# A change to a kernel

A Trainium2 kernel in raw Bass. Each change is traced through the code before it is run; then its result is given, and at the end why.

## The inputs

From the reference program:

~~~python
kernel_name = 'mk_gnn_ffn_d2_gnn_r8_d787f3'
~~~

The reference program's inputs, by name, type and shape:

~~~text
x: float32 [6250, 256]
src: int32 [106250]
dst: int32 [106250]
edge_weight: float32 [106250]
L0_ffn_Wr: float32 [256, 8]
L0_ffn_br: float32 [8]
L0_ffn_ln_g: float32 [8, 256]
L0_ffn_ln_b: float32 [8, 256]
L0_ffn_W1: float32 [8, 256, 1024]
L0_ffn_b1: float32 [8, 1024]
L0_ffn_W2: float32 [8, 1024, 256]
L0_ffn_b2: float32 [8, 256]
L1_gnn_W1: float32 [256, 256]
L1_gnn_b1: float32 [256]
L1_gnn_W2: float32 [256, 256]
L1_gnn_b2: float32 [256]
L1_gnn_gamma: float32 [256]
L1_gnn_beta: float32 [256]
L1_ffn_attention_mask: float32 [8, 1, 1, 512]
L1_ffn_wr: float32 [256, 1]
L1_ffn_br: float32 [1]
L1_ffn_w1: float32 [256, 1024]
L1_ffn_b1: float32 [1024]
L1_ffn_w2: float32 [1024, 256]
L1_ffn_b2: float32 [256]
~~~

## The kernel

This version passes the check below. Parts that the changes do not touch are left out, as marked.

~~~python
import itertools
from contextlib import ExitStack
import concourse.bass as bass
from concourse import mybir
P = 128
ALU = mybir.AluOpType
ACT = mybir.ActivationFunctionType
F32 = mybir.dt.float32
BF16 = mybir.dt.bfloat16
I32 = mybir.dt.int32
I16 = mybir.dt.int16
AX = mybir.AxisListType
# ... lines 13 to 34 left out
def gnn_program(nc, x, src, dst, edge_weight, Wr, br, ln_g, ln_b, W1, b1, W2, b2,
                gW1, gb1, gW2, gb2, gamma, beta, fwr, fbr, fw1, fb1, fw2, fb2, out):
    N, D = x.shape
    E = src.shape[0]
    NE, H = W1.shape[0], W1.shape[2]
    T = -(-N // P)
    LAST = N - (T - 1) * P
    KC = D // P
    HC = H // P
    NBLK = -(-E // P)
# ... lines 45 to 48 left out
    NI = -(-(NBLK + T - 1) // U) * U
    ROUNDS = NI // U
    assert U == 16
    NIT = -(-NI // P)
# ... lines 53 to 74 left out
    assert CH * NCH == T
    PP = 2 * P
    NT = 2 * ((2 * N - NE) // PP + NE)
    KSEL = max(1, N // 2) - 1
    PAIRS_ = -(-T // 2)
    FPAD = T * P + 2 * P
    with ExitStack() as ctx:
# ... lines 82 to 87 left out
        raw = dram("edges_as_given", [NBLK, 3, P], I32)
        rec = dram("edge_blocks", [NBLK, 3, P], I32)
# ... lines 90 to 95 left out
        WORK = 6700
        SMALL = 2536
        reg_a = sb("reg_a", [P, NE * KC * H])
        reg_b = sb("reg_b", [P, NE * HC * D])
        tables = sb("tables", [P, 4096 + 2048])
        work = sb("work", [P, WORK])
        small = sb("small", [P, SMALL])
        IOTA = sb("iota", [P, P])
        IDENT = sb("ident", [P, P])
# ... lines 105 to 108 left out
        WRS = sb("wrs", [P, KC, NE])
        B2B = sb("b2_rows", [P, NE * D])
        BRB = sb("brb", [P, NE + 1])
        rows = sb("rows", [1, NIP + 2 * NPR + NI + NI // 4 + NB4 + T], I16)
        etab = sb("etab", [1, NT + 4], I32)
        slot_t = sb("slot_t", [P, 3 * (NT + 2)])
        XACCf = reg_a[:, 0:T * (D + 1)]
        XACC = XACCf.rearrange("p (t d) -> p t d", d=D + 1)
        X = XACC[:, :, 0:D]
        W1B = [reg_a[:, k * KC * H:(k + 1) * KC * H].rearrange("p (c h) -> p c h", c=KC) for k in range(2)]
# ... lines 119 to 121 left out
        ACC = ACCf.rearrange("p (t d) -> p t d", d=D + 1)
        w2s = reg_b[:, :].rearrange("p (e c d) -> p e c d", e=NE, c=HC)
        w2ff = reg_b[:, :]
        recs = reg_b[:, T * D:T * D + NIT * 3 * P].bitcast(I32).rearrange("p (k a j) -> p k a j", k=NIT, a=3)
# ... lines 126 to 128 left out
        CD = work[:, 0:NIP]
        DREL = tables[:, 0:NIP]
        WT = tables[:, NIP:2 * NIP]
        SRCI = tables[:, 2 * NIP:3 * NIP].bitcast(I32)
# ... lines 133 to 136 left out
        assert 5 * NIP + NPR + 32 + 8 * T <= 6144
        RC2 = tables[:, NIP:3 * NIP].rearrange("p (k a j) -> p k a j", k=NIT, a=2)
        RC2I = tables[:, NIP:3 * NIP].bitcast(I32).rearrange("p (k a j) -> p k a j", k=NIT, a=2)
        fw1s = tables[:, 4096:4096 + KC * H].rearrange("p (c h) -> p c h", c=KC)
# ... lines 141 to 143 left out
        assert (HC - HC5) * D <= NIP
# ... lines 145 to 149 left out
        assert NIP <= 2 * NPR
        def carve(start, *sizes):
            views, at = [], start
            for n in sizes:
                views.append(work[:, at:at + n])
                at += n
            assert at <= WORK
# ... lines 157 to 159 left out
        DSTR, SRCR, PADR = DSTR.bitcast(I32), SRCR.bitcast(I32), PADR.bitcast(I32)
# ... lines 161 to 168 left out
        assert T * (D + 1) + (OHR + 8) * P <= NE * KC * H and OHR % 4 == 0 and NI % 4 == 0
        G, BOH8 = carve(0, UM * W, 2 * 246)
        G = G.rearrange("p (u w) -> p u w", w=W)
        GCf = work[:, 0:UC * (D + 1)]
        GC = GCf.rearrange("p (u w) -> p u w", w=D + 1)
        GC2 = work[:, 0:U2 * D].rearrange("p (u w) -> p u w", w=D)
# ... lines 175 to 180 stand in the diff
        OHT = ta[:, 0:8 * P].rearrange("p (s n) -> p s n", n=P)
        ROWB = ta[:, 8 * P:16 * P].bitcast(BF16).rearrange("p (k n) -> p k n", k=2)
        RANKS = ta[:, 16 * P:16 * P + 8 * T].rearrange("p (j t) -> p j t", t=T)
        RD = ta[:, 24 * P:24 * P + NIT * P // 2].bitcast(BF16).rearrange("p (k j) -> p k j", j=P)
# ... lines 185 to 189 left out
        assert at + 246 + 2 * 196 <= 6144
        assert 24 * P + NIT * P // 2 <= NE * KC * H - T * (D + 1) and 24 * P + 8 * T <= NE * KC * H - T * (D + 1)
# ... lines 192 to 195 left out
        BLKF, BLKT = reg_b[0:1, at:at + NIP], reg_b[0:1, at + NIP:at + 2 * NIP].bitcast(I32)
        assert at + 2 * NIP <= NE * HC * D
        SOHS = ta[:, 16 * P + 8 * T:24 * P + 8 * T].rearrange("p (k s n) -> p k s n", k=2, n=P)
        SOHA = work[:, 0:8 * P].rearrange("p (k s n) -> p k s n", k=2, n=P)
        DISTA = work[:, 8 * P:16 * P].rearrange("p (k s n) -> p k s n", k=2, n=P)
        SROW = ta[:, 8 * P:8 * P + NIT * P].bitcast(I32).rearrange("p (k j) -> p k j", j=P)
        SROWF = ta[:, 0:NIT * P].rearrange("p (k j) -> p k j", j=P)
        BSRC = tables[:, 3 * NIP:4 * NIP].bitcast(I32)
        DGQ = reg_b[:, T * D:T * D + 3 * P].rearrange("p (k n) -> p k n", n=P)
        QG = [reg_b[:, T * D + k * QW:T * D + (k + 1) * QW] for k in range(3)] + [B2B[:, 0:QW]]
        QG += [work[:, 16 * P + k * QW:16 * P + (k + 1) * QW] for k in range(4)]
        assert 16 * P + 4 * QW <= WORK
        QG = [q_.rearrange("p (b w) -> p b w", w=W) for q_ in QG]
        assert T * D + 3 * QW <= NE * HC * D and QW <= NE * D
        XR, XT, ZB = carve(0, 2 * CH * D, 2 * D, 2 * D)
        XR = XR.rearrange("p (s t d) -> p s t d", s=2, d=D)
        XT = XT.rearrange("p (s c n) -> p s c n", s=2, c=KC)
        ZB = ZB.rearrange("p (s d) -> p s d", s=2)
        TE = T * NE
        LG, PR, EQ, OHB, TOT, INC, TI = carve(0, TE, TE, TE, 2 * TE, 2 * TE, 2 * TE, 4 * T)
        A_OH = work[:, 0:8 * P]
        at = 9 * TE + 4 * T
        B_OH, C_OH = work[:, at:at + 16 * NT], work[:, at + 16 * NT:at + 24 * NT]
        assert 8 * P <= 3 * TE and at + 24 * NT <= WORK
# ... lines 220 to 224 left out
        PR3, EQ3, LG3 = (a_.rearrange("p (t e) -> p t e", e=NE) for a_ in (PR, EQ, LG))
        OH1, OH2 = (OHB[:, k * TE:(k + 1) * TE].rearrange("p (t e) -> p t e", e=NE) for k in range(2))
        EXC, PA = TOT[:, 0:TE], TOT[:, TE:2 * TE].rearrange("p (t e) -> p t e", e=NE)
        HILO = TI[:, 0:4 * T].rearrange("p (h s t) -> p h s t", h=2, s=2)
        TII = EQ[:, 0:4 * T].bitcast(I32).rearrange("p (h s t) -> p h s t", h=2, s=2)
        HTB, GX, XE, YO, HS = carve(0, HC * PP, 2 * D, KC * PP, 4 * D, D)
        HT = [h_.rearrange("p (c n) -> p c n", c=HC) for h_ in (HTB, tables[:, 4096:4096 + HC * PP])]
        GX = GX.rearrange("p (h d) -> p h d", h=2)
        XE = XE.rearrange("p (c n) -> p c n", c=KC)
        YO = YO.rearrange("p (b h d) -> p b h d", b=2, h=2)
        tb = reg_b[:, T * (D + 1):]
        GW1 = tb[:, 0:KC * D].rearrange("p (c d) -> p c d", c=KC)
        GB1B, GAMB, BETB, FB2B, FWRB, GFB, DUMP = (tb[:, (KC + k) * D:(KC + k + 1) * D] for k in range(7))
        GB2X = tb[:, (KC + 7) * D:(KC + 8) * D + 1]
        GW2X = tb[:, (KC + 8) * D + 1:(KC + 8) * D + 1 + KC * (D + 1)].rearrange("p (c d) -> p c d", c=KC)
        assert T * (D + 1) + (KC + 8) * D + 1 + KC * (D + 1) <= NE * HC * D
        FBR = BRB[:, NE:NE + 1]
        gate_t, gidx_t, sidx_t = (slot_t[:, k * (NT + 2):(k + 1) * (NT + 2)] for k in range(3))
        gidx_t, sidx_t = gidx_t.bitcast(I32), sidx_t.bitcast(I32)
# ... lines 244 to 248 left out
        PIDX = sm(32).bitcast(I32)
# ... lines 250 to 255 left out
        ZERO = sm(2 * NT)
# ... lines 257 to 259 left out
        DO, DI, T1 = sm(T), sm(T), sm(T)
# ... lines 261 to 264 left out
        ST, STI, BLF, ENF, NB49, INCL, OFF, KK, DK, TJ = (sm(T + 1) for _ in range(10))
        BSEL, KSL, ATB, ATK, ATC = (sm(NIT) for _ in range(5))
        BLKI = sm(NIT).bitcast(I32)
        STI = STI.bitcast(I32)
        VAL = sm(T)
        WV = sm(T)
        HITS = EQ[:, 0:7 * T].rearrange("p (k t) -> p k t", t=T)
# ... lines 272 to 278 stand in the diff
        CNTS = sm(7)
        BITS, SOME = CNT[:, 0:77].bitcast(I32).rearrange("p (r k) -> p r k", k=7), START1[:, 0:T]
        MINUS_G, MINUS_F = sm(1), sm(1)
        EDGE = sm(3).bitcast(I32)
        EF, EI = sm(4), sm(3).bitcast(I32)
        DISORDER = sm(1).bitcast(I32)
        assert taken[0] <= SMALL, taken[0]
        ps = [ctx.enter_context(nc.psum_tensor(f"bank{k}", [P, 512], F32)) for k in range(8)]
        sems = {}
        def z(name):
            if name not in sems:
                sems[name] = ctx.enter_context(nc.semaphore(name))
            return sems[name]
# ... lines 292 to 311 left out
        def rows_out(k, before, n=None):
            each = (NCH + 1 - k) // 2
            return z(f"rows_out{k}"), 16 * (before * each + (each if n is None else n))
        assert EC % 2 == 0
# ... lines 316 to 351 left out
        MOE_STEPS = NT // 2
        SEARCH = [(28, 3), (25, 3), (22, 3), (19, 3), (16, 3), (13, 3), (10, 3), (7, 3), (4, 3), (1, 3), (0, 1)]
        MOE = dict(tag="moe", tiles=NT, tiles_before=0, bias=4 * NE, gelu=ACT.Gelu, table=xn2_t, target=x2_t)
        TILES_BEFORE = dict(rt=0, c1=T, c2=2 * T)
        AHEAD = 3
        assert AHEAD < UC // 4
        def gathered(tag, g):
            each = [16 * min(4, NBLK - 4 * k) for k in range(NB4)]
            return sum(each[g % (UC // 4):g + 1:UC // 4])
        for_tiles = [(2 * j, min(2, T - 2 * j)) for j in range(PAIRS_)]
        READY = [NI if 2 * j + 2 > T - 1 else (2 * j + 2) * (NBLK + T - 1) // (T - 1) for j in range(PAIRS_)]
        assert T % 2 == 1 and NBLK + T - 1 <= NI
# ... lines 364 to 376 stand in the diff
            return RC2[:, i // P, 0, i % P:i % P + 1]
        def source_rank(i):
            return RC2I[:, i // P, 1, i % P:i % P + 1]
        def gathered2(g):
            first = sum(16 * min(4, NBLK - 4 * k) for k in range(NB4) if k % (UC // 4) == g % (U2 // 4))
            return z(f"conv_in{g % (U2 // 4)}"), first + 64 * (g // (U2 // 4) + 1)
        def expert(engine, j):
            return nc.values_load_multi_w_load_instructions(
                etab[0:1, bass.ds(j, 1)], engines=[engine], min_val=0, max_val=NE - 1,
                skip_runtime_bounds_check_because=IN_RANGE)[1][0]
        def per_node(a_, n=NE):
# ... lines 388 to 404 left out
        def _(sp):
# ... lines 406 to 411 left out
            for c in range(NCH):
                n = CH - (c == NCH - 1)
                sp.dma_start(X[:, c * CH:c * CH + n, :], nodes(x, c, n)).then_inc(z(f"x_in{c}"), 16)
            sp.dma_start(X[0:LAST, T - 1, :], x[(T - 1) * P:N, :]).then_inc(z(f"x_in{NCH - 1}"), 16)
            full = (NBLK - 1) * P
            for a, arr in enumerate((dst, src, edge_weight.bitcast(I32))):
# ... lines 418 to 431 left out
            sp.dma_start(BRB[:, 0:NE], row1(br, NE)).then_inc(z("par_in"), 16)
# ... lines 433 to 455 left out
            sp.dma_start(B2B[:], row1(b2.rearrange("e d -> (e d)"), NE * D)).then_inc(z("b2_in"), 16)
            for c in range(NCH + 3):
                if c < NCH:
                    sp.wait_ge(z("s_add"), NPR)
                    sp.dma_start(nodes(x2_t, c), X[:, c * CH:(c + 1) * CH, :]).then_inc(z("x1_out"), 16)
                if c >= 3:
                    sp.wait_ge(*norms("ln1", "norm", c - 2))
                    sp.dma_start(nodes(xn2_t, c - 3), ACC[:, (c - 3) * CH:(c - 2) * CH, 0:D]
                                 ).then_inc(z(f"rows_out{(c - 3) % 2}"), 16)
            sp.dma_start(x2_t[T * P:FPAD, :].rearrange("(k p) d -> p k d", p=P), X[:, 0:2, :]).then_inc(z("x1_out"), 16)
# ... lines 466 to 470 left out
            for e in range(NE):
                sp.dma_start(w2s[:, e, :, :], W2[e].rearrange("(c p) d -> p c d", p=P)).then_inc(z("w2_in"), 16)
            sp.wait_ge(z("experts_set"), 1)
            for j in range(NT // 2):
# ... lines 475 to 479 left out
            for k in range(2):
                sp.wait_ge(z(f"net_added{k}"), 16 * (NT // 2))
            for c in range(NCH):
                sp.dma_start(X[:, c * CH:(c + 1) * CH, :], nodes(x2_t, c)).then_inc(z(f"x_in{c}"), 16)
            for to, a in ((GW1, gW1), (GW2X[:, :, 0:D], gW2)):
# ... lines 485 to 494 left out
            def reloads():
                for r in range(T):
                    v = table_offsets(SP_, ROW_P[:, r:r + 1], T - 1)
                    sp.dma_start(X[:, r, :], x2_t[bass.ds(v[0] * P, P), :]).then_inc(z(f"x_in{r // CH}"), 16)
# ... lines 499 to 517 left out
            for r in range(0, T - 1, 2):
                v = table_offsets(SP_, ROW_P[:, r:r + 1], T - 2)
                sp.wait_ge(z("sum_set"), r + 1)
                sp.dma_start(out[bass.ds(v[0] * P, P), :], X[:, r, :]).then_inc(z("sum_out"), 16)
            sp.wait_ge(z("sum_set"), T)
            sp.dma_start(out[(T - 1) * P:N, :], X[0:LAST, T - 1, :]).then_inc(z("sum_out"), 16)
# ... lines 524 to 526 left out
            for k in range(2):
                sp.wait_ge(z(f"net_added{k}"), 16 * (NT // 2))
        @block.gpsimd
        def _(pool):
            g = nc.gpsimd
            ok = dict(allow_small_or_imprecise_dtypes=True)
            g.iota(IOTA[:], [[1, P]], base=0, channel_multiplier=0, **ok).then_inc(z("const"), 1)
# ... lines 534 to 537 left out
            g.memset(IDENT[:], 0.0).then_inc(z("const"), 1)
# ... lines 539 to 630 left out
            for k in range(2):
                pool.wait_ge(z(f"net_added{k}"), 16 * (NT // 2))
            pool.wait_ge(z("net_mm2"), NT)
# ... lines 634 to 643 left out
        def _(act):
# ... lines 645 to 664 left out
            for chunks, stds in ((range(0, LN_A), range(0, LN_B)), (range(LN_A, NCH), range(LN_B, NCH))):
                for c in stds:
                    ln_std("ln0", c)
                for c in chunks:
                    ln_apply("ln0", c, lambda i: X[:, c * CH + i, :], lambda i: XN[:, c * CH + i, :])
# ... lines 670 to 679 left out
            for q in range(EARLY, NQ):
                if by_act(q):
                    k, user = q // 2 % 2, hots_user(q)
                    act.wait_ge(z("s_rel"), q + 1)
                    for b_ in range(4):
                        ins = a.activation(DISTA[:, k, b_, :], IOTA[:], ACT.Abs, bias=relative(q)[:, b_:b_ + 1],
# ... lines 686 to 713 left out
            def evacuate(tag, t):
# ... lines 715 to 717 left out
                a.copy(XT[:, t % 2, :, :].rearrange("p c n -> p (c n)"), ps[t % 2][:, 0:D]).then_inc(z("tile_xt"), 1)
            inv_root("do", DI)
            for c in range(NCH + 1):
                if c < NCH:
                    ln_std("ln1", c, 0, True)
                if c >= 1:
                    ln_apply("ln1", c - 1, lambda i: X[:, (c - 1) * CH + i, :], lambda i: ACC[:, (c - 1) * CH + i, 0:D], 0,
# ... lines 725 to 731 left out
            scale_onehots("moe", NT, 2 * T)
            network(**MOE)
            for c in range(NCH + 1):
                if c < NCH:
                    ln_std("ln3", c)
                if c >= 1:
                    if c >= 3:
                        act.wait_ge(*rows_out((c - 1) % 2, 1, (c - 1) // 2))
                    ln_apply("ln3", c - 1, lambda i: X[:, (c - 1) * CH + i, :], lambda i: XR[:, (c - 1) % 2, i, :])
            def target_hots(tag):
                def distances(i):
                    if i >= 8:
                        act.wait_ge(z("conv_oh"), i - 4)
                    for k in range(i, i + 4):
                        ins = a.activation(DIST[:, k % 8, :], IOTA[:], ACT.Abs, bias=DREL[:, k:k + 1], scale=-1.0)
# ... lines 747 to 760 left out
            for t in range(T):
# ... lines 762 to 764 left out
                act.wait_ge(z("lin1"), t + 1)
                if c >= 2 and t % CH == 0:
                    act.wait_ge(*rows_out(c % 2, 2, c // 2))
                a.activation(XR[:, c % 2, t % CH, :], ZB[:, t % 2, :], ACT.Relu, scale=DO[:, t:t + 1]
                             ).then_inc(z("relu1"), 1)
# ... lines 770 to 778 stand in the diff
                a.activation(SQ[:, s_, r:r + n], MV[:, s_, r:r + n, 1], ACT.Sqrt, bias=EPSC
                             ).then_inc(z(f"norm_std_{which}"), 1)
            def normed5(j):
                r, n = for_tiles[j]
                act.wait_ge(z("norm_scale_a"), 3 * NCH + j + 1)
                for t in range(r, r + n):
                    ins = a.activation(ACC[:, t, 0:D], ACC[:, t, 0:D], ACT.Identity, bias=NB[:, 0, t:t + 1],
                                       scale=RS[:, 0, t:t + 1])
                ins.then_inc(z("norm_norm_a"), 1)
            def normed4(j):
                r, n = for_tiles[j]
                act.wait_ge(z("norm_scale_b"), j + 1)
                for t in range(r, r + n):
                    a.activation(ACC[:, t, 0:D], X[:, t, :], ACT.Identity, bias=NB[:, 1, t:t + 1], scale=RS[:, 1, t:t + 1])
                for t in range(r, r + n):
                    ins = a.activation(X[:, t, :], X[:, t, :], ACT.Identity, bias=NB[:, 1, t:t + 1], scale=RS1[:, t:t + 1])
                ins.then_inc(z("norm_norm_b"), 1)
            def inputs2(j):
                n = for_tiles[j][1]
                act.wait_ge(z("net_tr"), MOE_STEPS + j + 1)
                act.wait_ge(z("net_mm1"), (MOE_STEPS + j) * HC)
                a.copy(XE2[:, :, 0:n * P], ps[bank_f(j)[0]][:, 0:KC * PP].rearrange("p (c n) -> p c n", c=KC)[:, :, 0:n * P]
                       ).then_inc(z("net_xe"), 1)
            def gelu2(j, k0):
                n = for_tiles[j][1]
                if j:
                    act.wait_ge(z("net_mm2"), NT + j)
                act.wait_ge(z("net_mm1"), (MOE_STEPS + j) * HC + k0 + 2)
                for k in (k0, k0 + 1):
                    a.activation(HT2[:, k, 0:n * P], bank_u(j, k0)[:, k % 2 * PP:k % 2 * PP + n * P], ACT.Gelu_apprx_tanh,
                                 bias=PT[:, 4 * NE + NE * HC + k:4 * NE + NE * HC + k + 1]).then_inc(z("net_gelu"), 1)
            def distances2(i):
                if i >= 8:
                    act.wait_ge(z("conv_oh"), NI + i - 4)
                for k in range(i, i + 4):
                    ins = a.activation(DIST[:, k % 8, :], IOTA[:], ACT.Abs, bias=in_rank(k), scale=-1.0)
# ... lines 815 to 817 left out
            for i in range(0, END + 16, 4):
# ... lines 819 to 826 left out
                for p_ in range(i - 15, i - 11):
# ... lines 828 to 835 left out
                    for j in due(AT_NORM4, p_):
                        normed4(j)
                    for j in due(AT_XE, p_):
                        if j < TAIL_J:
                            inputs2(j)
                    for h, at in enumerate(AT_GELU):
                        for j in due(at, p_):
                            if j < TAIL_J:
                                gelu2(j, 2 * h)
            for j in range(TAIL_J, PAIRS_):
# ... lines 846 to 848 left out
            for r in range(1, T - 1, 2):
                v = table_offsets(ACT_, ROW_P[:, r:r + 1], T - 2)
                act.wait_ge(z("sum_set"), r + 1)
                act.dma_start(out[bass.ds(v[0] * P, P), :], X[:, r, :]).then_inc(z("sum_out"), 16)
        @block.vector
        def _(v):
# ... lines 855 to 869 left out
            def ln_scale(tag, c, s=0, extra=None, twice=False, plus_one=None):
# ... lines 871 to 875 left out
                if twice:
                    step(v.tensor_scalar(VAR2[:, w_], MV[:, s, w_, 1], 1.0 + EPS, EPS * EPS, ALU.mult, ALU.add))
                    newton(r, T1[:, 0:CH], VAR2[:, w_], 0.0)
                else:
                    newton(r, T1[:, 0:CH], MV[:, s, w_, 1], EPS)
# ... lines 881 to 885 left out
            v.memset(X[96:P, T - 1, :], 0.0)
# ... lines 887 to 904 left out
            v.tensor_scalar(SGN, IOTA[:, 1:T], -0.5, None, ALU.add).then_inc(z("small_set"), 1)
# ... lines 906 to 1072 left out
            HI = DG.rearrange("p k n -> p (k n)").bitcast(I32)
# ... lines 1074 to 1087 left out
            def tile_hots(n):
                step(v.tensor_tensor(BOH8[n % 2][:, 0:8, :], per_column(IOTA[:, 0:T], 8), in_columns(SB[:, 8 * n:8 * n + 8], T),
# ... lines 1090 to 1101 left out
            def targets(n):
# ... lines 1103 to 1116 left out
                step(v.tensor_reduce(POS, RANKS, AX.X, ALU.add))
                v.tensor_tensor(PIDX[:, n % 4 * 8:n % 4 * 8 + 8], POS, OUT_OF[:, 8 * n:8 * n + 8], ALU.add
                                ).then_inc(z("m_idx"), 1)
            def sources(n):
                u0 = 8 * n % UM
                if 8 * n >= UM:
                    for u in range(u0, u0 + 8, 4):
                        v.wait_ge(z(f"ring_dma{u // 4}"), 64 * (8 * n // UM))
# ... lines 1125 to 1131 stand in the diff
                    v.tensor_tensor(DGQ[:, 0:g_, :], per_column(IDENT[:], g_), in_columns(attr, P), ALU.mult
                                    ).then_inc(z("pair_diag"), 1)
                for k in range(0, NIT, 3):
                    w_ = min(3, NIT - k)
                    diagonal(ATK[:, k:k + w_])
                    yield True
# ... lines 1138 to 1149 left out
                step(v.tensor_scalar(ENDS[:, 0:P], IOTA[:], 4.0, 3.0, ALU.mult, ALU.add))
                step(v.tensor_scalar(ENDS[:, P:NB4], IOTA[:, 0:NB4 - P], 4.0, 4.0 * P + 3.0, ALU.mult, ALU.add))
                v.tensor_tensor(CMPB, in_columns(ATK[:, 0:NIT], NB4), per_column(ENDS, NIT), ALU.is_le
                                ).then_inc(z("pair_diag"), 1)
                yield True
# ... lines 1155 to 1157 left out
                for part, (st, nblk, q0) in enumerate(((START1, NBA, 0), (START2, NBB, QUADS[0]))):
                    groups, n = GROUPS[part], 2 * QUADS[part]
                    for _ in attributes(st, nblk, J14, groups, True):
                        yield False
# ... lines 1162 to 1164 left out
                    for attr, to, scale in ((ATB, ROW_SA[:, w_], float(D + 1)), (ATK, ROW_SB[:, w_], 1.0),
                                            (ATC, CSP[:, w_], 1.0)):
                        diagonal(attr[:, 0:groups])
                        yield True
                        v.wait_ge(z("pair_row"), r + 1)
                        step(v.tensor_scalar(to, ps[6 + r % 2][0:to.shape[0], 0:n], scale, None, ALU.mult))
                        r += 1
                    v.engine_nop().then_inc(z("table_set"), 1)
# ... lines 1173 to 1182 stand in the diff
                flat = DGQ.rearrange("p k n -> p (k n)")
                step(v.tensor_scalar(flat[:, 0:T], PERM, COL3[:, 1:2], None, ALU.mult))
                step(v.tensor_scalar(flat[:, T:2 * T], PERM, COL3[:, 2:3], None, ALU.mult))
                v.tensor_scalar(flat[:, 2 * T:3 * T], PERM, PCOL, None, ALU.mult).then_inc(z("pair_diag"), 1)
                yield True
                v.wait_ge(z("pair_row"), r + 1)
                bank = ps[6 + r % 2]
                step(v.tensor_copy(NB49[:, 0:T], bank[:, 0:T]))
# ... lines 1191 to 1193 left out
                yield False
                step(v.tensor_copy(ROW_P, TILER[0:1, :]))
                own(TILER, TILEC)
                step(v.tensor_scalar(LESS, TILER, TILEC, None, ALU.is_gt))
                for _ in offsets(NBLK, J7, NIT):
                    yield False
                step(v.tensor_scalar(BLKI, ATK, 3.0, None, ALU.mult))
                step(v.tensor_scalar(BLKS, ATK, 3.0, 1.0, ALU.mult, ALU.add))
# ... lines 1202 to 1214 left out
            def s_onehots(q):
# ... lines 1216 to 1219 left out
                v.tensor_tensor(hots(q), per_column(IOTA[:], 4),
# ... lines 1221 to 1248 left out
            for n in range(NB8):
# ... lines 1250 to 1255 left out
                if n >= 2:
                    assert next(side, False) == (n in ROW_AT)
# ... lines 1258 to 1274 left out
            def inv_root(tag, r, y):
# ... lines 1276 to 1278 left out
                newton(r, T1, y, 0.0)
            def invert(tag, tiles, steps, value):
                low, high = (HILO[:, k, :, :].rearrange("p s t -> p (s t)") for k in (1, 0))
                for n in range(0, steps, 4):
# ... lines 1283 to 1285 left out
                    v.tensor_tensor(C_OH[:, k:k + m, 0:tiles], per_column(IOTA[:, 0:tiles], m), in_columns(high[:, n:n + m], tiles),
                                    ALU.is_equal).then_inc(z("inv_oh"), m)
                    v.tensor_tensor(A_OH[:, k:k + m, :], per_column(IOTA[:], m), in_columns(low[:, n:n + m], P), ALU.is_equal)
# ... lines 1289 to 1309 left out
            def network(tag, tiles, tiles_before, **_):
# ... lines 1311 to 1324 left out
                def result(j, e):
                    b_ = B2B[:, bass.ds(e * D, D)] if experts else FB2B
                    for h in range(2):
# ... lines 1328 to 1331 left out
                        v.tensor_tensor(YO[:, j % 2, h, :], ps[5 + n % 3][:, 0:D], b_, ALU.add).then_inc(z("net_y"), 1)
                        v.wait_ge(z("net_y"), n + 1)
# ... lines 1334 to 1403 left out
            v.tensor_tensor(DG, per_column(IDENT[:], NIT), in_columns(ATB, P), ALU.mult).then_inc(z("pair_diag"), 1)
# ... lines 1405 to 1407 left out
            l3 = ps[2][:, 0:TE].rearrange("p (t e) -> p t e", e=NE)
            step(v.tensor_tensor(LG3, l3, per_node(RS1), ALU.mult))
            step(v.tensor_tensor(LG3, LG3, per_column(BRB[:, 0:NE], T), ALU.add))
            step(v.tensor_reduce(RM, LG3, AX.X, ALU.max))
            step(v.tensor_tensor(LG3, LG3, per_node(RM), ALU.subtract))
            v.engine_nop().then_inc(z("logits_set"), 1)
            v.tensor_scalar(DESC, IOTA[:, 0:NE], -1.0, float(NE), ALU.mult, ALU.add)
# ... lines 1415 to 1419 left out
            step(v.tensor_reduce(RM, PR3, AX.X, ALU.add))
            step(v.reciprocal(RM, RM))
            step(v.tensor_tensor(PR3, PR3, per_node(RM), ALU.mult))
            def largest(oh, m):
                step(v.tensor_reduce(m, PR3, AX.X, ALU.max))
                step(v.tensor_tensor(EQ3, PR3, per_node(m), ALU.is_equal))
                step(v.tensor_tensor(EQ3, EQ3, per_column(DESC, T), ALU.mult))
                step(v.tensor_reduce(RM, EQ3, AX.X, ALU.max))
# ... lines 1428 to 1447 left out
            step(v.tensor_copy(EXC.rearrange(et, e=NE), ps[1][:, 0:TE].rearrange("p (t e) -> p e t", e=NE)))
# ... lines 1449 to 1451 left out
            end, start = INC[:, 0:TE].rearrange(et, e=NE)[:, :, T - 1], EXC.rearrange(et, e=NE)[:, :, 0]
# ... lines 1453 to 1457 left out
            step(v.tensor_tensor_scan(TOFF, ONES[:, 0:NE], TLN, 0.0, ALU.mult, ALU.add))
            step(v.tensor_tensor(TOFF, TOFF, TLN, ALU.subtract))
            step(v.scalar_tensor_tensor(PB, TOFF, float(PP), start, ALU.mult, ALU.subtract))
            r3 = ps[0][:, 0:TE].rearrange("p (t e) -> p t e", e=NE)
            step(v.tensor_tensor(PA, r3, EXC.rearrange("p (e t) -> p t e", e=NE), ALU.add))
            step(v.tensor_tensor(PA, PA, per_column(PB, T), ALU.add))
            for k, oh in enumerate((OH1, OH2)):
                step(v.tensor_tensor(oh, oh, PA, ALU.mult))
                step(v.tensor_reduce(PK[:, k, :], oh, AX.X, ALU.add))
# ... lines 1467 to 1469 left out
            step(v.tensor_scalar(IDT, IOTA[:, 0:T], float(P), PCOL, ALU.mult, ALU.add))
            step(v.tensor_scalar(IDT, IDT, 1.0, None, ALU.add))
            places(PK, 2)
            ef = work[:, 0:NT // 2]
            step(v.tensor_scalar(ef, IOTA[:, 0:NT // 2], TOFF[:, 1:2], None, ALU.is_ge))
            for e in range(2, NE):
                step(v.scalar_tensor_tensor(ef, IOTA[:, 0:NT // 2], TOFF[:, e:e + 1], ef, ALU.is_ge, ALU.add))
            step(v.tensor_copy(etab[0:1, 0:NT // 2], ef[0:1, :]))
            v.engine_nop().then_inc(z("experts_set"), 1)
            invert("moe", NT, 2 * T, GT.rearrange("p s t -> p (s t)"))
            v.wait_ge(z("b2_in"), 16)
            network(**MOE)
            for c in range(NCH + 1):
                if c < NCH:
                    v.wait_ge(z(f"x_in{c}"), 16 * (2 + (c == NCH - 1)))
                    ln_stats("ln3", c, lambda i: X[:, c * CH + i, :])
                if c >= 1:
                    ln_scale("ln3", c - 1, extra=DO)
# ... lines 1488 to 1494 left out
            step(v.tensor_scalar(RM, ACC[:, :, D], 1.0, None, ALU.max))
            inv_root("di", DI, RM)
            v.wait_ge(z("tail_in"), 8 * 16)
            v.wait_ge(*norms("ln3", "norm", NCH))
            def product(tag, width, t, to, bias):
                v.wait_ge(z("tile_mm"), t + 1 + TILES_BEFORE[tag])
                return v.scalar_tensor_tensor(to, ps[2 + t % 4][:, 0:width], DI[:, t:t + 1], bias, ALU.mult, ALU.add)
            for t in range(T):
# ... lines 1503 to 1507 left out
                v.tensor_tensor(X[:, t, :], X[:, t, :], BETB, ALU.add).then_inc(z("beta_in"), 1)
            v.memset(ACCf, 0.0).then_inc(z("acc_zero"), 1)
            for k in range(2):
                v.wait_ge(*rows_out(k, 2))
            v.wait_ge(z("acc_zero"), 2)
            v.engine_nop().then_inc(z("conv_ready"), 1)
            def product2(j):
# ... lines 1515 to 1521 stand in the diff
                r, n = for_tiles[j]
                for h in range(n):
                    ins = v.bn_stats(MV6[:, s_, h, :], of(r + h))
                step(ins)
# ... lines 1526 to 1528 left out
            def scale2(j, s_, which, before, plus_one=None):
                r, n = for_tiles[j]
# ... lines 1531 to 1535 left out
                newton(rs, T1[:, 0:n], MV[:, s_, w_, 1], EPS)
# ... lines 1537 to 1540 left out
            def residual2(j):
                r, n = for_tiles[j]
                w_ = slice(r, r + n)
                v.wait_ge(z("norm_norm_a"), 3 * NCH + j + 1)
                step(v.tensor_tensor(ACC[:, w_, 0:D], ACC[:, w_, 0:D], per_column(GAMB, n), ALU.mult))
                step(v.tensor_tensor(X[:, w_, :], X[:, w_, :], ACC[:, w_, 0:D], ALU.add))
                stats2(j, 1, lambda t: X[:, t, :], "b")
            def score2(j):
                r, n = for_tiles[j]
                w_ = slice(r, r + n)
                v.wait_ge(z("norm_scale_b"), j + 1)
                step(v.scalar_tensor_tensor(T1[:, 0:n], MV[:, 0, w_, 0], MINUS_G, ACC[:, w_, D], ALU.mult, ALU.add))
                step(v.tensor_tensor(T1[:, 0:n], T1[:, 0:n], RS[:, 0, w_], ALU.mult))
                step(v.tensor_tensor(WV[:, w_], T1[:, 0:n], WV[:, w_], ALU.add))
                step(v.scalar_tensor_tensor(T1[:, 0:n], MV[:, 1, w_, 0], MINUS_F, WV[:, w_], ALU.mult, ALU.add))
                step(v.tensor_tensor(T1[:, 0:n], T1[:, 0:n], RS[:, 1, w_], ALU.mult))
                step(v.tensor_scalar(WV[:, w_], T1[:, 0:n], FBR, None, ALU.add))
            def result2(j):
                r, n = for_tiles[j]
                v.wait_ge(z("net_mm2"), NT + j + 1)
                v.tensor_tensor(ACC[:, r:r + n, 0:D], ps[bank_f(j)[1]][:, 0:n * D].rearrange("p (h d) -> p h d", d=D),
                                per_column(FB2B, n), ALU.add).then_inc(z("net_y"), 1)
            side = itertools.chain(score_parts(), search_parts())
            for i in range(END):
                if i < NI:
# ... lines 1566 to 1576 left out
                    if i == 14:
                        v.wait_ge(z("side_tr"), 5)
                        step(v.tensor_copy(DI, ps[5][:, 0:T]))
                    if i % 4 == 2:
                        next(side, None)
# ... lines 1582 to 1592 left out
                for j in due(AT_Y, i):
                    if j < TAIL_J:
                        result2(j)
            assert next(side, "none") == "none"
# ... lines 1597 to 1602 left out
            def count(scores, bound, op):
                return counted(v.scalar_tensor_tensor(T1, scores, bound, VAL, op, ALU.mult, accum_out=CNTS[:, 0:1]))
            THR, SIGN, KTH, NEED = (SC[:, k:k + 1] for k in range(2, 6))
            CAND, KEEP = SC[:, 6:13], SC[:, 13:20]
            total = count(WV, ZEROC, ALU.is_ge)
# ... lines 1608 to 1610 left out
            step(v.scalar_tensor_tensor(RM, WV, SIGN, VAL, ALU.mult, ALU.mult))
            step(v.tensor_tensor(RM, RM, SOME, ALU.add))
            step(v.memset(THR, 0.0))
            for r, (low, bits) in enumerate(SEARCH):
                n = (1 << bits) - 1
                step(v.tensor_tensor(CAND[:, 0:n].bitcast(I32), BITS[:, r, 0:n], THR.bitcast(I32).to_broadcast([P, n]),
                                     ALU.bitwise_or))
                step(v.tensor_tensor(HITS[:, 0:n, :], per_column(RM, n), in_columns(CAND[:, 0:n], T), ALU.is_ge))
                total = counted(v.tensor_reduce(CNTS[:, 0:n], HITS[:, 0:n, :], AX.X, ALU.add), n)
                step(v.tensor_scalar(KEEP[:, 0:n], total, KTH, 3.0e38, ALU.is_ge, ALU.mult))
                step(v.tensor_tensor(KEEP[:, 0:n], CAND[:, 0:n], KEEP[:, 0:n], ALU.min))
                step(v.tensor_reduce(SC[:, 20:21], KEEP[:, 0:n], AX.X, ALU.max))
                step(v.tensor_tensor(THR, THR, SC[:, 20:21], ALU.max))
            step(v.tensor_scalar(THR, THR, SIGN, None, ALU.mult))
            total = count(WV, THR, ALU.is_gt)
            step(v.tensor_scalar(NEED, total, -1.0, float(KSEL), ALU.mult, ALU.add))
            step(v.scalar_tensor_tensor(EQ[:, 0:T], WV, THR, VAL, ALU.is_equal, ALU.mult))
# ... lines 1628 to 1630 left out
            step(v.tensor_scalar(INC[0:T, 0:T], LESS[0:T, :], SC[0:T, 20:21], None, ALU.mult))
            v.engine_nop().then_inc(z("mark_set"), 1)
            v.wait_ge(z("mark_rank"), 2)
            step(v.scalar_tensor_tensor(RM, ps[0][:, 0:T], NEED, EQ[:, 0:T], ALU.is_lt, ALU.mult))
# ... lines 1635 to 1647 stand in the diff
                for b in range(1, T):
                    pe.wait_ge(z("mask_set"), b)
                    for h in range(2):
                        ins = pe.matmul(ps[7][0:52, 0:EC // 2], PICK[0:EP, 51 - b:103 - b],
# ... lines 1652 to 1698 left out
            for k in range(NIT):
# ... lines 1700 to 1702 left out
                for a_ in range(3):
                    src_ = RF[:, k, a_, :] if a_ < 2 else recs[:, k, 2, :].bitcast(F32)
                    ins = pe.transpose(ps[3 + k % 2][:, a_ * P:(a_ + 1) * P], src_, IDENT[:])
# ... lines 1706 to 1770 left out
            def tile_products(tag, t, width, rhs, bank, at, between=None):
                def transposes(t_):
                    if t_ >= 2:
                        pe.wait_ge(z("tile_xt"), t_ - 1 + TILES_BEFORE[tag])
# ... lines 1775 to 1783 left out
                pe.wait_ge(z("tile_xt"), t + 1 + TILES_BEFORE[tag])
# ... lines 1785 to 1788 left out
            def network(tag, tiles, tiles_before, **_):
                pairs, before = tiles // 2, tiles_before // 2
                experts = tag == "moe"
                def transposes(j):
# ... lines 1793 to 1796 left out
                    for h in range(2):
                        for c in range(KC):
                            ins = pe.transpose(ps[0][:, c * PP + h * P:c * PP + (h + 1) * P],
                                               GX[:, h, c * P:(c + 1) * P], IDENT[:])
                    ins.then_inc(z("net_tr"), 1)
                def product1(j):
# ... lines 1803 to 1805 left out
                    for k in range(HC):
                        if j and k % 2 == 0:
                            pe.wait_ge(z("net_gelu"), (j - 1 + before) * HC + k + 2)
                        for c in range(KC):
                            w_ = (W1B[j % 2] if experts else fw1s)[:, c, k * P:(k + 1) * P]
                            ins = pe.matmul(ps[1 + k // 2][:, k % 2 * PP:(k % 2 + 1) * PP], w_, XE[:, c, :],
                                            start=(c == 0), stop=(c == KC - 1))
                        ins.then_inc(z("net_mm1"), 1)
                def product2(j, e):
                    pe.wait_ge(z("net_gelu"), (j + 1 + before) * HC)
                    for h in range(2):
                        n = 2 * (j + before) + h
                        if n >= 3:
                            pe.wait_ge(z("net_y"), n - 2)
# ... lines 1820 to 1843 left out
            def item_products(tag):
# ... lines 1845 to 1848 left out
                after = places(0)
                for i in range(NI):
                    if i % 4 == 0:
                        need, offs = after
                        pe.wait_ge(z(f"{tag}_landed"), need)
                    if i % 4 == 1 and i + 3 < NI:
                        after = places(i + 3)
# ... lines 1856 to 1863 left out
            for k in range(NIT):
                n = min(P, NBLK - k * P)
                ins = pe.transpose(ps[6 + k // 4][:, k % 4 * P:k % 4 * P + n], SROWF[0:n, k, :], IDENT[0:n, 0:n])
            ins.then_inc(z("side_tr"), 1)
            pe.transpose(ps[3][:, 0:P], PT[:], IDENT[:]).then_inc(z("side_tr"), 1)
            pe.wait_ge(*norms("ln1", "norm", 1))
            for t in range(T):
                def normed(t_):
                    pe.wait_ge(*norms("ln1", "norm", t_ // CH + 1))
                tile_products("rt", t, NE, lambda c: WRS[:, c, :], 2, t * NE, normed)
            pe.wait_ge(z("bsrc_set"), 1)
            pe.wait_ge(z("rec_f"), 2 * NIT)
            for k in range(NIT):
                for a_ in range(2):
                    ins = pe.transpose(ps[4 + k // 2][:, (k % 2 * 2 + a_) * P:(k % 2 * 2 + a_ + 1) * P], RC2[:, k, a_, :], IDENT[:])
# ... lines 1879 to 1885 left out
            inversion("moe", NT, 2 * T)
            pe.wait_ge(z("w2_in"), 16 * NE)
# ... lines 1888 to 1893 left out
            for t in range(T):
                if t >= 4:
                    pe.wait_ge(z("lin1"), t - 3)
                tile_products("c1", t, D, lambda c: GW1[:, c, :], 2 + t % 4, 0)
# ... lines 1898 to 1908 stand in the diff
                pe.wait_ge(z("column_set"), 1)
# ... lines 1910 to 1916 stand in the diff
                r, n = for_tiles[j]
                pe.wait_ge(z("norm_norm_b"), j + 1)
                if j:
                    pe.wait_ge(z("net_y"), NT + (j if j < LAST_J else j - 1))
                for h in range(n):
                    for c in range(KC):
                        ins = pe.transpose(ps[bank_f(j)[0]][:, c * PP + h * P:c * PP + (h + 1) * P],
                                           ACC[:, r + h, c * P:(c + 1) * P], IDENT[:])
                ins.then_inc(z("net_tr"), 1)
            def forward_units(j, k0):
                n = for_tiles[j][1]
# ... lines 1928 to 1930 left out
                if j or k0:
                    pe.wait_ge(z("net_gelu"), (MOE_STEPS + j) * HC + k0 - 2 * (j > TAIL_J or j == TAIL_J and k0 > 0))
                for k in (k0, k0 + 1):
                    for c in range(KC):
                        ins = pe.matmul(bank_u(j, k0)[:, k % 2 * PP:k % 2 * PP + n * P], fw1s[:, c, k * P:(k + 1) * P], XE2[:, c, 0:n * P],
                                        start=(c == 0), stop=(c == KC - 1))
                    ins.then_inc(z("net_mm1"), 1)
            def forward_rows(j, h, k0):
# ... lines 1939 to 1943 left out
                if k0 and h == for_tiles[j][1] - 1:
                    ins.then_inc(z("net_mm2"), 1)
            def forward_tail():
                for j in range(TAIL_J, PAIRS_):
                    forward_inputs(j)
                    forward_units(j, 0)
                    yield
                    for k in range(2, HC, 2):
                        forward_units(j, k)
# ... lines 1953 to 1958 stand in the diff
            for i in range(END):
                if i == 4:
                    pe.transpose(ps[4][0:T, 0:P], DI, IDENT[:]).then_inc(z("side_tr"), 1)
                if i == 12:
# ... lines 1963 to 1968 left out
                for j in due(AT_FTR, i):
                    if j < TAIL_J:
                        forward_inputs(j)
                for h, at in enumerate(AT_F1):
                    for j in due(at, i):
                        if j < TAIL_J:
                            forward_units(j, 2 * h)
                for h, at in enumerate(AT_F2):
                    for j in due(at, i):
                        if j < TAIL_J:
# ... lines 1979 to 1988 left out
            for n, (_, bits) in enumerate([(0, 1)] + SEARCH + [(0, 1)]):
# ... lines 1990 to 1992 left out
                next(left, None)
# ... lines 1994 to 2020 left out
~~~

## The check

Each version is built for the chip and then run in the instruction-level simulator with its race detector on. The run must end, and the outputs must be finite and agree with the reference within bounds. A version can fail by a data race, a semaphore race, a deadlock, NaN or inf, wrong values, a read of memory that it has not written, or a refusal by the build. The simulator fills memory that was never written with NaN and refuses most reads of bytes that still belong to an earlier tile.

## Change 1, to the kernel above

~~~diff
--- before.py
+++ after.py
@@ -175,6 +175,8 @@
         assert U2 * D >= 9 * T * NE + 4 * T and U2 * D + 4 * D <= WORK
         XT2 = work[:, U2 * D:U2 * D + 2 * D]
         XE2 = work[:, U2 * D + 2 * D:U2 * D + 4 * D].rearrange("p (c n) -> p c n", c=KC)
+        XT3 = work[:, 0:2 * D]
+        assert 2 * D <= 2 * T * NE
         HT2 = B2B[:, 0:HC * PP].rearrange("p (c n) -> p c n", c=HC)
         BOHP = [BOH8[:, k * 246:(k + 1) * 246].bitcast(BF16)[:, 0:10 * T].rearrange("p (j t) -> p j t", t=T) for k in range(2)]
         BOH8 = [b_[:, 1:10, :] for b_ in BOHP]
@@ -272,7 +274,7 @@
         RM, PK = sm(T), sm(2 * T).rearrange("p (s t) -> p s t", s=2)
         DESC, TOFF, TLN, PB = (sm(NE) for _ in range(4))
         TILER, LESS, PERM = START2[:, 0:T], ENF[:, 0:T], FIXS[:, 0:T]
-        NBS, BLS, KEY, BLKS = DO, DI, T1, KSL.bitcast(I32)
+        NBT, BLS, KEY, BLKS = DO, DI, T1, KSL.bitcast(I32)
         COL3, TILEC, ATT = sm(4), sm(1), sm(NIT)
         TLI = sm(NE).bitcast(I32)
         SC = sm(24)
@@ -364,13 +366,17 @@
         LAST_J = PAIRS_ - 1
         DIT = GW1.rearrange("p c d -> p (c d)")[0:T, 0:P]
         def due(after, i):
-            return [j for j in range(PAIRS_) if READY[j] + after + 10 * (j == LAST_J) == i]
+            return [j for j in range(PAIRS_) if READY[j] + after + (j == LAST_J) == i]
         AT_TR, AT_MM, AT_SUM, AT_STD5, AT_SCALE5, AT_NORM5, AT_ADD, AT_STD4, AT_SCALE4, AT_NORM4 = 4, 10, 13, 16, 18, 21, 24, 28, 30, 33
         AT_FTR, AT_XE, AT_F1, AT_GELU, AT_F2, AT_Y = 38, 41, (44, 48, 52, 56), (46, 50, 54, 58), (61, 62, 63, 64), 67
-        TAIL_J = next(j for j in range(PAIRS_) if READY[j] + AT_FTR > NI + 1)
-        END = READY[LAST_J] + AT_NORM4 + 11
+        TAIL_J = next(j for j in range(PAIRS_) if READY[j] + AT_FTR >= NI)
+        END = READY[LAST_J] + AT_NORM4 + 2
         def bank_f(j):
             return (6, 6) if j < LAST_J else (5, 4)
+        def banks_l(j):
+            return (4, (5, 4)) if j < LAST_J else (2, (1,))
+        def turned_rows(j):
+            return XT2 if j < LAST_J else XT3
         def bank_u(j, k0):
             return ps[3 if j >= TAIL_J and k0 // 2 % 2 else 7]
         def in_rank(i):
@@ -770,9 +776,9 @@
             def transposed2(j):
                 r, n = for_tiles[j]
                 act.wait_ge(z("tile_tr"), 2 * T + j + 1)
-                if j:
+                if 0 < j < LAST_J:
                     act.wait_ge(z("tile_mm"), 2 * T + j)
-                a.copy(XT2[:, 0:n * D], ps[4][:, 0:n * D]).then_inc(z("tile_xt"), 1)
+                a.copy(turned_rows(j)[:, 0:n * D], ps[banks_l(j)[0]][:, 0:n * D]).then_inc(z("tile_xt"), 1)
             def std2(j, which, s_, before):
                 r, n = for_tiles[j]
                 act.wait_ge(z(f"norm_var_{which}"), before + j + 1)
@@ -1125,7 +1131,7 @@
                 v.tensor_copy(G[:, u0:u0 + 8, D + 1], SRCI[:, 8 * n:8 * n + 8]).then_inc(z("m_src"), 1)
             def pair_tables():
                 r = 0
-                step(v.tensor_copy(NBS, NB49[:, 0:T]))
+                step(v.tensor_copy(NBT, NB49[:, 0:T]))
                 step(v.tensor_copy(BLS, BLF[:, 0:T]))
                 def diagonal(attr):
                     g_ = attr.shape[1]
@@ -1173,10 +1179,10 @@
                 def own(row, to):
                     step(v.scalar_tensor_tensor(JUNK[:, 0:T], row, 1.0, IDENT[:, 0:T], ALU.mult, ALU.mult, accum_out=to))
                 yield False
-                step(v.scalar_tensor_tensor(KEY, NBS, 64.0, IOTA[:, 0:T], ALU.mult, ALU.add))
+                step(v.scalar_tensor_tensor(KEY, NBT, 64.0, IOTA[:, 0:T], ALU.mult, ALU.add))
                 step(v.memset(KEY[:, T - 1:T], FAR))
                 own(KEY, COL3[:, 0:1])
-                own(NBS, COL3[:, 1:2])
+                own(NBT, COL3[:, 1:2])
                 own(BLS, COL3[:, 2:3])
                 step(v.tensor_scalar(JUNK[:, 0:T], KEY, COL3[:, 0:1], None, ALU.is_lt, ALU.add, accum_out=COL3[:, 3:4]))
                 step(v.tensor_scalar(PERM, IOTA[:, 0:T], COL3[:, 3:4], None, ALU.is_equal))
@@ -1515,7 +1521,7 @@
                 r, n = for_tiles[j]
                 v.wait_ge(z("tile_mm"), 2 * T + j + 1)
                 for h in range(n):
-                    ins = v.scalar_tensor_tensor(ACC[:, r + h, :], ps[5 - h][:, 0:D + 1], DI[:, r + h:r + h + 1], GB2X, ALU.mult, ALU.add)
+                    ins = v.scalar_tensor_tensor(ACC[:, r + h, :], ps[banks_l(j)[1][h]][:, 0:D + 1], DI[:, r + h:r + h + 1], GB2X, ALU.mult, ALU.add)
                 step(ins)
                 stats2(j, 0, lambda t: ACC[:, t, 0:D], "a")
             def stats2(j, s_, of, which):
@@ -1635,13 +1641,19 @@
             step(v.scalar_tensor_tensor(T1, WV, THR, VAL, ALU.is_gt, ALU.mult))
             step(v.tensor_tensor(RM, RM, T1, ALU.add))
             step(v.tensor_tensor(WV, WV, RM, ALU.mult))
+            def output(t):
+                v.scalar_tensor_tensor(X[:, t, :], ACC[:, t, 0:D], WV[:, t:t + 1], X[:, t, :], ALU.mult, ALU.add
+                                       ).then_inc(z("sum_set"), 1)
+            v.wait_ge(z("net_y"), NT + TAIL_J)
+            v.wait_ge(z("norm_norm_b"), PAIRS_)
+            for t in range(2 * TAIL_J):
+                output(t)
             for j in range(TAIL_J, PAIRS_):
                 result2(j)
-            v.wait_ge(z("net_y"), NT + PAIRS_)
-            v.wait_ge(z("norm_norm_b"), PAIRS_)
-            for t in range(T):
-                v.scalar_tensor_tensor(X[:, t, :], ACC[:, t, 0:D], WV[:, t:t + 1], X[:, t, :], ALU.mult, ALU.add
-                                       ).then_inc(z("sum_set"), 1)
+                v.wait_ge(z("net_y"), NT + j + 1)
+                r, n = for_tiles[j]
+                for t in range(r, r + n):
+                    output(t)
         @block.tensor
         def _(pe):
             def dst_counts():
@@ -1898,11 +1910,11 @@
             def turned(j):
                 r, n = for_tiles[j]
                 pe.wait_ge(z("conv_add"), NI + READY[j])
-                if j:
+                if 0 < j < LAST_J:
                     pe.wait_ge(z("norm_var_a"), 3 * NCH + j)
                 for h in range(n):
                     for c in range(KC):
-                        ins = pe.transpose(ps[4][:, (h * KC + c) * P:(h * KC + c + 1) * P], ACC[:, r + h, c * P:(c + 1) * P], IDENT[:])
+                        ins = pe.transpose(ps[banks_l(j)[0]][:, (h * KC + c) * P:(h * KC + c + 1) * P], ACC[:, r + h, c * P:(c + 1) * P], IDENT[:])
                 ins.then_inc(z("tile_tr"), 1)
             def linear2(j):
                 r, n = for_tiles[j]
@@ -1910,7 +1922,7 @@
                 pe.wait_ge(z("tile_xt"), 2 * T + j + 1)
                 for h in range(n):
                     for c in range(KC):
-                        ins = pe.matmul(ps[5 - h][:, 0:D + 1], XT2[:, (h * KC + c) * P:(h * KC + c + 1) * P], GW2X[:, c, :],
+                        ins = pe.matmul(ps[banks_l(j)[1][h]][:, 0:D + 1], turned_rows(j)[:, (h * KC + c) * P:(h * KC + c + 1) * P], GW2X[:, c, :],
                                         start=(c == 0), stop=(c == KC - 1))
                 ins.then_inc(z("tile_mm"), 1)
             def forward_inputs(j):
@@ -1953,6 +1965,7 @@
                         yield
                     for h in range(for_tiles[j][1]):
                         forward_rows(j, h, 0)
+                        yield
                         forward_rows(j, h, HC // 2)
                         yield
             pe.wait_ge(z("conv_ready"), 2)
~~~

### Trace

1. The hunks in order.
 - Views: `XT3 = work[:, 0:2 * D]` is added.
 - `NBS` is renamed `NBT` (still `DO`); the later uses are renamed with it.
 - Schedule: the last pair's delay in `due` goes from 10 to 1. `TAIL_J` now tests `>= NI` instead of `> NI + 1`. `END` goes from READY+44 to READY+35. `banks_l` and `turned_rows` are added.
 - ACT `transposed2`: the last pair drops its `tile_mm` wait, reads bank 2 and writes XT3.
 - DVE `product2`: the last pair reads bank 1.
 - DVE end: `output(t)` runs for the first 2*TAIL_J tiles before the tail `result2` calls, then pair by pair.
 - PE `turned`: the last pair drops its `norm_var_a` wait and writes bank 2. `linear2` writes bank 1.
 - PE `forward_tail`: a further `yield` follows the first half of each row product.

2. Sizes. The `BOH8` strip is 246 fp32 words, or 492 bf16, and holds `10*T`, with T odd: T = 49. So `PAIRS_` = 25 and `LAST_J` = 24, a pair with n = 1. `D+1` must fit a bank, and `(h*KC+c+1)*P` with h = 1 must fit 512 columns, which suits D = 256, KC = 2. `AT_F1` has four entries at `2*h`, so HC = 8. `src` has 106250 entries, so NBLK is 831 and NBLK+48 is 879. With U = 16, NI = 880.

3. Rename. Is any old `NBS` left? The printed uses, the writer `tensor_copy(NBT, ...)` and the readers `KEY` and `own(NBT, ...)`, all have the new name. The bytes are still `DO`. Nothing printed changes in data.

4. XT3 and banks 1 and 2. XT3 lies over the first part of `GC2`, the gathered-row ring. Could ACT overwrite rows still in use? `turned(24)` first executes `pe.wait_ge(z("conv_add"), NI + READY[j])` with READY[24] = NI, thus 2*NI: every item of the second convolution has been added. ACT waits for `tile_tr` at 2*T + 25, which follows on PE. The ring rows have been consumed by then. HITS starts at 2*TE, and the assert keeps XT3 below it. The full bank map of the convolution is in left-out lines; for item results the same `conv_add` wait covers banks 1 and 2. XT3 is written once by ACT, before `linear2(24)` waits for `tile_xt`, so the dropped `tile_mm` and `norm_var_a` waits protected XT2 and banks 4 and 5 only, which pair 24 no longer touches here.

5. END. The last `normed4` is at NI+33+1 = 914, and END = 915. ACT's loop goes to END+16 = 931 exclusive, so the last i is 928 and p_ runs 913 to 916. Step 914 is reached. The pairs below TAIL_J need `AT_Y` below END: READY[j]+38 < 880 gives READY[j]+67 < 909. That fits.

6. TAIL_J. READY[j] = (2j+2)*(NBLK+48)//48 for j up to 23. READY[j] and READY[j]+38, with M = NBLK+48 = 879:
 - j = 22: 46*M//48 gives 842, and +38 gives 880.
 - j = 21: 805, and 843.
 - j = 23: 879, and 917.
 - j = 24: NI = 880, and 918.
 Old test, `> 881`: false for j = 22 and true for j = 23, so TAIL_J = 23. New test, `>= 880`: true for j = 22. READY[21] is 37 lower, so TAIL_J is 22 after the change. Pair 22 therefore moves from the loop into the tail.

7. Who produces `net_y` for pair 22 now? In the DVE loop, `if j < TAIL_J: result2(j)` skips j = 22. The printed issue point is `for j in range(TAIL_J, PAIRS_): result2(j)` at the end, after `count(WV, THR, ...)`, after the whole SEARCH loop and after `v.wait_ge(z("mark_rank"), 2)`. At the end of the main loop `net_y` stands at NT+22 (pairs 0 to 21).

8. Who waits for it? `forward_inputs(j)` on PE holds `if j: pe.wait_ge(z("net_y"), NT + (j if j < LAST_J else j - 1))`.
 - j = 22: NT+22, met.
 - j = 23: NT+23, which needs `result2(22)`.
 - j = 24: NT+23.
 With the old TAIL_J = 23 the value NT+23 was produced inside the main loop, so both tail pairs passed. Does another line supply the missing one? `network` supplies the NT of the expert part; afterwards `result2` alone adds one per pair. The wait is also needed, since `bank_f(22)` and `bank_f(23)` are both bank 6.

9. When does PE reach that wait? `for n, (_, bits) in enumerate([(0, 1)] + SEARCH + [(0, 1)])` has 1+11+1 = 13 trips, each with `next(left, None)`. For pair 22 the generator yields after units 0, 2, 4 and 6 (four), then for h = 0 and h = 1 after each half of the rows (four with the added yield): eight. Trips n = 0 to 7 use these. Trip n = 8 resumes into `forward_inputs(23)` and issues the wait for NT+23.

10. Can DVE get to `result2(22)` from there? PE has served counts up to n = 8: the first total plus eight search rounds. DVE's round at n = 9 needs `counted(...)`, whose cross-partition total is PE's work of trip 9, behind the blocked wait on PE's queue. TensorE's reordering, per the Trainium skill's TensorE page, only pulls weight loads ahead, and a wait on the sequencer is not passed by later matmuls. The lines inside `counted` and 1990 to 1992 are left out, but the loop's 13 entries match DVE's 13 totals one for one. So PE waits for DVE's `result2(22)`, and DVE waits for PE's total of trip 9.

11. Would the added yield alone matter? With eight pieces per pair of two tiles it only shifts the blocking trip: without it the block would come at trip 6. Whether the generator is drained after 13 trips is in left-out lines, but the block comes before that question arises.

12. Output order. `output(t)` for t < 44 reads ACC rows completed by pairs below 22, under `net_y` NT+22 and `norm_norm_b` 25. This part is sound but is reached only after the search.

13. Weighing. XT3, banks 1 and 2 and the shorter END close on the `conv_add` wait and the step counts. The fault is the move of pair 22 into the tail: its result is issued after the search, while `forward_inputs(23)` demands it in the midst of the search. This follows from queue order on every schedule, given NI = 880 and TAIL_J = 22. The remaining doubt is the left-out counting lines. The forecast is a deadlock between PE and DVE.

Verdict before the run: it deadlocks (chance of passing: 10 in 100).

### Result

The version deadlocked.

~~~text
DeadlockException: Deadlock detected!
simulate(): machine quiescent with 25 timeline(s) still parked — deadlock:
  core 0 I-31437: parked on SemWait { wait: SyncWait { sync_type: semaphore, id: 177, ant_name: Some("net_tr"), wait_mode: sem_ge_imm, wait_value: Some(80), wait_reg: None }, receive_overhead_ns: 4 }
  core 0 I-62832: parked on SemWait { wait: SyncWait { sync_type: semaphore, id: 249, ant_name: Some("cnt_sum"), wait_mode: sem_ge_imm, wait_value: Some(10), wait_reg: None }, receive_overhead_ns: 7 }
  core 0 I-93825: parked on SemWait { wait: SyncWait { sync_type: semaphore, id: 244, ant_name: Some("net_y"), wait_mode: sem_ge_imm, wait_value: Some(135), wait_reg: None }, receive_overhead_ns: 29 }
[cut]
~~~

## Trying a fix

Steps 8 to 10 found this fault: with NT = 112, `net_y` 135 is PE's NT+23 in `forward_inputs(23)`; `net_tr` 80 is ACT's 56+24; `cnt_sum` 10 is likely DVE's tenth total. The message is cut. Restoring the `TAIL_J` bound returns `result2(22)` to the loop; thirteen pieces then fit thirteen trips.

~~~diff
--- before.py
+++ after.py
@@ -370,5 +370,5 @@
         AT_TR, AT_MM, AT_SUM, AT_STD5, AT_SCALE5, AT_NORM5, AT_ADD, AT_STD4, AT_SCALE4, AT_NORM4 = 4, 10, 13, 16, 18, 21, 24, 28, 30, 33
         AT_FTR, AT_XE, AT_F1, AT_GELU, AT_F2, AT_Y = 38, 41, (44, 48, 52, 56), (46, 50, 54, 58), (61, 62, 63, 64), 67
-        TAIL_J = next(j for j in range(PAIRS_) if READY[j] + AT_FTR >= NI)
+        TAIL_J = next(j for j in range(PAIRS_) if READY[j] + AT_FTR > NI + 1)
         END = READY[LAST_J] + AT_NORM4 + 2
         def bank_f(j):
@@ -1966,5 +1966,6 @@
                     for h in range(for_tiles[j][1]):
                         forward_rows(j, h, 0)
-                        yield
+                        if j < LAST_J:
+                            yield
                         forward_rows(j, h, HC // 2)
                         yield
~~~

Pair 22 issues its result at step 909, below END = 915, so NT+23 arrives before the search. Pair 23 has eight pieces and pair 24 five, which exactly fill thirteen `next` calls; keeping the added yield for pair 24 would give fourteen. The remaining risk is a fault hidden until now: the left-out uses of banks 1 and 2, or the order of the last pair's steps beside pair 22's forward work. Chance of passing: 83 in 100.

The patched version passed the check.

The run confirms that `result2(22)` in the main loop cures the deadlock; the patched version was not run on a chip. It gives up the change's `TAIL_J` line, so pair 22 no longer overlaps the search, and pair 24's added yield. No run tested that second hunk alone: whether a fourteenth piece would be drained rests on left-out lines, so its need is a guess.

## Why change 1 failed

The rule is that a wait must not stand on a queue ahead of work that the producer of its increment needs first. It comes from the code's own wait cycle between PE and DVE. In the kernel before the change, `> NI + 1` gave a `TAIL_J` of 23, so the increment was issued inside the main loop. The Trainium skill's debugging page lists unsatisfiable semaphore waits as a cause of hangs, so a chip would hang too (not run).

The trace in hindsight. Steps 7 to 10 hold and decided the case: pair 22's result is issued after the search, while pair 23's inputs ask for it at trip 8.

Step 2's HC = 8 was inferred, and step 10 leaned on the left-out `counted`. The results settle what mattered: `TAIL_J` is 22 after the change, and eight yields precede the block.

Step 4's view of banks 1 and 2 rested partly on left-out lines. The patched version keeps `banks_l`, XT3 and the shorter `END`, and it passed. Step 11's question of the drain stays open, because the patched version's tail has only as many pieces as there are printed `next(left, None)` calls.

To carry over. When a threshold moves a pipeline stage from a main loop to a tail, recompute which pairs move and check every wait on that stage's semaphore against where its increments are now issued, especially when the waiting engine also serves the loop that stands before the tail.
